# A change to a kernel

A Trainium2 kernel in raw Bass. Each change is traced through the code before it is run; then its result is given, and at the end why.

## The inputs

From the reference program:

~~~python
kernel_name = 'mk_audio_tower_d1_tok_audfeat256_r4_fd2af5'
~~~

The reference program's inputs, by name, type and shape:

~~~text
x: float32 [32, 750, 64]
L0_tok_w: float32 [5, 1, 64]
L0_tok_b: float32 [64]
L0_tok_gamma: float32 [64]
L0_tok_beta: float32 [64]
L0_tok_alpha: float32 [64]
L0_attn_f_in_w: float32 [256, 64]
L0_attn_f_conv_w: float32 [128, 4]
L0_attn_f_conv_b: float32 [128]
L0_attn_f_xproj_w: float32 [48, 128]
L0_attn_f_dt_w: float32 [128, 16]
L0_attn_f_dt_b: float32 [128]
L0_attn_f_A_log: float32 [128, 16]
L0_attn_f_D: float32 [128]
L0_attn_f_out_w: float32 [64, 128]
L0_attn_b_in_w: float32 [256, 64]
L0_attn_b_conv_w: float32 [128, 4]
L0_attn_b_conv_b: float32 [128]
L0_attn_b_xproj_w: float32 [48, 128]
L0_attn_b_dt_w: float32 [128, 16]
L0_attn_b_dt_b: float32 [128]
L0_attn_b_A_log: float32 [128, 16]
L0_attn_b_D: float32 [128]
L0_attn_b_out_w: float32 [64, 128]
L0_ffn_gate_w: float32 [64, 8]
L0_ffn_gate_b: float32 [8]
L0_ffn_W1: float32 [8, 64, 128]
L0_ffn_b1: float32 [8, 128]
L0_ffn_W2: float32 [8, 128, 64]
L0_ffn_b2: float32 [8, 64]
~~~

## The kernel

This version passes the check below. Parts that the changes do not touch are left out, as marked.

~~~python
from contextlib import ExitStack
import concourse.bass as bass
from concourse import mybir
ALU = mybir.AluOpType
ACT = mybir.ActivationFunctionType
AX = mybir.AxisListType
F32 = mybir.dt.float32
P = 128
CLIPS, TOKENS, CH = 32, 375, 64
PAIRS = CLIPS // 2
TAPS = 5
DIN, NSTATE, RANK, CTAPS = 128, 16, 16, 4
ND, NN = 32, 4
DG, NG = DIN // ND, NSTATE // NN
UNITS = 4
STEPS = UNITS * DG
EXPERTS, HID = 8, 128
AHEAD = 2
LOG_MARGIN = 2.0 ** -23
CHUNKS, CT = 3, 125
COLS = {}
for _name, _n in (("tok_w", TAPS), ("tok_b", 1), ("gamma", 1), ("beta", 1), ("alpha", 1), ("conv_b", 2), ("dt_b", 2),
                  ("D", 2), ("a_log", 2 * DG * NG), ("b1", EXPERTS), ("eps_clip", 1), ("eps_ln", 1), ("one", 1)):
    COLS[_name] = (sum(n for _, n in COLS.values()), _n)
NCOLS = sum(n for _, n in COLS.values())
def wait(eng, semaphore, count):
    if not isinstance(count, int) or count > 0:
        eng.wait_ge(semaphore, count)
def load_constants(nc, ctx, d):
    shapes = {
        "cols": [P, NCOLS], "ident": [P, P], "center": [P, P], "average": [P, P],
        "sel_d": [P, DG, P], "sum_n": [P, ND],
        "wz": [P, 2, DIN], "wbc": [P, 2, 2 * NSTATE], "wo": [P, 2, 2, P],
    }
    return {n: (ctx.enter_context(nc.sbuf_tensor("c_" + n, s, F32)), d[n]) for n, s in shapes.items()}
def token_phase(nc, c, h, w, d):
    with ExitStack() as ctx:
        def sb(name, shape, dt=F32):
            return ctx.enter_context(nc.sbuf_tensor(name, shape, dt))
        def sem(name):
            return ctx.enter_context(nc.semaphore(name))
        SLOTS = 4
        taps = ((1, 0), (0, 1), (1, 1), (0, 2), (1, 2))
        PE_TAPS = 3
# ... lines 45 to 59 left out
        ps_conv = ctx.enter_context(nc.psum_tensor("ps_conv", [P, 2, 512], F32))
        ps_stat = ctx.enter_context(nc.psum_tensor("ps_stat", [P, 2, 512], F32))
        ps_wdt = ctx.enter_context(nc.psum_tensor("ps_wdt", [P, 2, 512], F32))
# ... lines 63 to 83 left out
        late = [(wx, d["wx"]), (conv_rep, d["conv_rep"]), (xdt, d["xdt"]), (dtw, d["dtw"])]
        def col(name, k=0, rows=P):
            at = COLS[name][0] + k
            return c["cols"][0][0:rows, at:at + 1]
        block = ctx.enter_context(nc.Block())
        @block.sync
        def _(sp):
            for name in ("cols", "ident"):
                t, src = c[name]
                sp.dma_start(t[:], src).then_inc(consts_in, 16)
            def load_x(pair, k):
                sp.dma_start(x[:, k, :, 1:TOKENS + 1], d["x"][pair]).then_inc(x_in[k], 16)
            sp.wait_ge(x_zeroed, 1)
            for k in range(SLOTS):
                load_x(k, k)
            with sp.Fori(1, PAIRS // SLOTS) as i:
                for k in range(SLOTS):
                    pair = SLOTS * i + k
                    sp.wait_ge(tap_added, 2 * (pair - SLOTS) + 2)
                    load_x(pair, k)
        @block.scalar
        def _(act):
# ... lines 106 to 110 left out
            for name in ("wz", "wbc", "wo", "sel_d", "sum_n"):
                t, src = c[name]
                act.dma_start(t[:], src).then_inc(weights_in, 16)
            act.preload_act_table_set("natural_log_exp_and_others")
            act.sem_inc(slot_free, 2)
            act.wait_ge(consts_in, 64)
# ... lines 117 to 160 left out
        def _(v):
            v.memset(x[:, :, :, 0:TOKENS + 2:TOKENS + 1], 0.0).then_inc(x_zeroed, 1)
            v.wait_ge(consts_in, 64)
            for t in range(PE_TAPS):
                v.tensor_scalar(tap[:, t, :], c["ident"][0][:], col("tok_w", t), None, ALU.mult).then_inc(taps_made, 1)
            with v.Fori(0, PAIRS // SLOTS) as i:
                for k in range(SLOTS):
                    n = SLOTS * i + k
                    v.wait_ge(slot_free, n + 3)
                    for t in range(PE_TAPS, TAPS):
                        parity, at = taps[t]
                        v.scalar_tensor_tensor(h[:, n, :], x[:, k, parity, at:at + TOKENS], col("tok_w", t), h[:, n, :],
                                               ALU.mult, ALU.add).then_inc(tap_added, 1)
                        v.wait_ge(tap_added, 2 * n + t - PE_TAPS + 1)
                    v.bn_stats(stats[:, n, :], h[:, n, :]).then_inc(stat_done, 1)
# ... lines 176 to 181 left out
            v.wait_ge(dve, 1)
            v.scalar_tensor_tensor(dev[:], ps_stat[:, 0, 0:PAIRS], -1.0, mean[:], ALU.mult, ALU.add).then_inc(dve, 1)
            v.wait_ge(dve, 2)
            v.tensor_tensor(dev2[:], dev[:], dev[:], ALU.mult).then_inc(dve, 1)
            v.wait_ge(dve, 3)
            v.tensor_tensor(dev2[:], dev2[:], mv[:, :, 1], ALU.add).then_inc(dve, 1)
            v.wait_ge(rstd_steps, 2)
            v.tensor_scalar(scale[:], scale[:], col("gamma"), None, ALU.mult).then_inc(dve, 1)
            v.wait_ge(dve, 5)
            v.scalar_tensor_tensor(shift[:], ps_stat[:, 0, 0:PAIRS], -1.0, scale[:], ALU.mult, ALU.mult).then_inc(dve, 1)
            v.wait_ge(dve, 6)
            v.tensor_scalar(shift[:], shift[:], col("beta"), None, ALU.add).then_inc(dve, 1)
            with v.Fori(0, PAIRS // 2) as i:
                for k in range(2):
                    n = 2 * i + k
                    tile = h[:, n, :]
                    v.wait_ge(normal, n + 1)
                    v.tensor_scalar(neg[:, k, :], tile, 0.0, col("alpha"), ALU.min, ALU.mult).then_inc(neg_made, 1)
                    v.wait_ge(neg_made, n + 1)
                    v.scalar_tensor_tensor(tile, tile, 0.0, neg[:, k, :], ALU.max, ALU.add).then_inc(h_done, 1)
            v.wait_ge(h_done, PAIRS)
        @block.gpsimd
        def _(g):
            g.wait_ge(weights_in, 144)
            for r in range(2):
                src = wx[:, r, :].unsqueeze(1).to_broadcast([P, 2, DIN])
                g.tensor_tensor(w["wk"][:, r, :, :], src, conv_rep[:, r, :, :], ALU.mult).then_inc(pool_weights, 1)
            g.wait_ge(consts_in, 64)
            for r in range(2):
                g.tensor_scalar(w["skip"][:, r, :], c["ident"][0][:], col("D", r), None, ALU.mult).then_inc(pool_weights, 1)
            g.wait_ge(act_weights, 1)
            g.tensor_scalar(w["decay"][:, 1, :], w["decay"][:, 0, :], -1.0, None, ALU.mult).then_inc(pool_weights, 1)
            g.wait_ge(pool_weights, 5)
def col2(c, name):
    at, n = COLS[name]
    return c["cols"][0][:, at:at + n]
def stage_jobs(s, has_next, has_before):
    jobs = []
    if has_next:
        jobs += {0: ["cen"], 1: ["var"], 3: ["x0", "z0"], 4: ["x1", "z1"], 5: ["x2", "z2"], 6: ["x3", "z3"],
                 7: ["dt0", "dt1"], 8: ["dt2", "dt3"], 9: ["bc0"], 10: ["bc1"], 11: ["bc2"], 12: ["bc3"]}.get(s, [])
    if s == 2 and has_before:
        jobs.append("out1")
    if s == 11:
        jobs.append("out0")
    return jobs
def pair_jobs(has_next, has_before):
    return [j for s in range(STEPS) for j in stage_jobs(s, has_next, has_before)]
PROLOGUE = [j for j in pair_jobs(True, False) if j != "out0"]
N_PRO, N_FIRST, N_MID = len(PROLOGUE), len(pair_jobs(True, False)), len(pair_jobs(True, True))
class Jobs:
    def __init__(self, names, base, parity):
        self.names, self.base, self.parity = names, base, parity
    def number(self, job):
        return self.base + self.names.index(job)
    def bank(self, job):
        return (self.parity + self.names.index(job)) % 2
def jobs_of(pair, has_next, has_before):
    assert N_MID % 2 == 0
    if not has_before:
        return Jobs(pair_jobs(has_next, False), N_PRO, N_PRO % 2)
    return Jobs(pair_jobs(has_next, True), N_PRO + N_FIRST + N_MID * (pair - 1), (N_PRO + N_FIRST) % 2)
PROLOGUE_JOBS = Jobs(PROLOGUE, 0, 0)
_before_tail = N_PRO + N_FIRST + N_MID * (PAIRS - 2) + len(pair_jobs(False, True))
TAIL_JOBS = Jobs(["out1"], _before_tail, _before_tail % 2)
def mamba_phase(nc, c, h, w, bc_dram, dl_dram):
    with ExitStack() as ctx:
        def sb(name, shape, dt=F32):
            return ctx.enter_context(nc.sbuf_tensor(name, shape, dt))
        def ps(name, shape):
            return ctx.enter_context(nc.psum_tensor(name, shape, F32))
        def sem(name):
            return ctx.enter_context(nc.semaphore("m_" + name))
        T = TOKENS
        PAD = CTAPS - 1
# ... lines 257 to 260 left out
        two = sb("two", [P, 2, T + 2 * PAD])
        xs = sb("xs", [P, 2, UNITS, T])
        sz = sb("sz", [P, 2, UNITS, T])
        dl = sb("dl", [P, UNITS, T])
        du = sb("du", [P, 2, UNITS, T])
        pre = sb("pre", [P, UNITS, T])
        tmp = sb("tmp", [P, UNITS, T])
        bc = sb("bc", [2 * NSTATE, UNITS, T])
        brep = sb("brep", [P, 2, NG, T])
        crep = sb("crep", [P, 2, NG, T])
        drep = sb("drep", [P, 2, DG, T])
        dec = sb("dec", [P, 4, NG * T + 1])
        st = sb("st", [P, 4, NG, T])
        yz = sb("yz", [P, 2, T])
        res = sb("res", [P, 2, T])
        ps_du = ps("ps_du", [P, 2, 512])
        ps_y = ps("ps_y", [P, 512])
        ps_job = ps("ps_job", [P, 2, 512])
        ps_b = ps("ps_b", [P, 3 * 512])
        zeroed = sem("zeroed")
        job_ready = sem("job_ready")
# ... lines 282 to 294 left out
        d_in = [sem("d_in0"), sem("d_in1")]
        b_in = [sem("b_in0"), sem("b_in1")]
        c_in = [sem("c_in0"), sem("c_in1")]
        du_rep = sem("du_rep")
        decay_ready = sem("decay_ready")
        drive_ready = sem("drive_ready")
        state_ready = sem("state_ready")
        weighted = sem("weighted")
        summed = sem("summed")
        gated = sem("gated")
        added = sem("added")
        def const(name):
            return c[name][0]
        def col(name, k=0):
            at = COLS[name][0] + k
            return c["cols"][0][:, at:at + 1]
        def decay_col(r, g, n):
            at = r * DG * NG + g * NG + n
            return w["decay"][:, 1, at:at + 1]
        def seg(r):
            return slice(1, T) if r == 0 else slice(0, T - 1)
        def arrivals(q, u):
            return 64 * (UNITS // 2 * q + u // 2 + 1)
        def run_pairs(prologue, pair_body, tail, engine):
            prologue()
            pair_body(0, 0, jobs_of(0, True, False), True, False)
            with engine.Fori(0, (PAIRS - 2) // 2) as i:
                for k in range(2):
                    q = 2 * i + 1 + k
                    pair_body(q, (1 + k) % 2, jobs_of(q, True, True), True, True)
            q = PAIRS - 1
            pair_body(q, q % 2, jobs_of(q, False, True), False, True)
            tail()
        block = ctx.enter_context(nc.Block())
        flat = "p a b -> p (a b)"
        @block.sync
        def _(sp):
            def stack(q):
                sp.wait_ge(un_ready, q + 1)
                for b in range(2):
                    rows = un[CH * b:CH * b + CH]
                    sp.dma_start(two[0:CH, b, :], rows).then_inc(two_in, 16)
                    sp.dma_start(two[CH:P, b, 0:T + 2 * PAD - 2], rows[:, 2:]).then_inc(two_in, 16)
            def write(q, k):
                sp.wait_ge(dl_ready, q + 1)
                sp.dma_start(dl_dram[k], dl[:]).then_inc(dl_out, 16)
                sp.wait_ge(job_taken, job_numbers(q).number("bc3") + 1)
                sp.dma_start(bc_dram[k], bc[:]).then_inc(bc_out, 16)
            numbers = {}
            def job_numbers(q):
                return numbers["of"]
            def read_delta(q, k, u):
                if u == 0:
                    sp.wait_ge(dl_out, 16 * (q + 1))
                wait(sp, decay_ready, DG * (UNITS * q + u - 1))
                for n in range(NN):
                    rows = slice(ND * n, ND * n + ND)
                    sp.dma_start(drep[rows, u % 2], dl_dram[k, :, u, :].rearrange("(g d) t -> d g t", g=DG))\
                      .then_inc(d_in[u % 2], 16)
            def read_states(q, k, u, first, buf, arrived, used):
                if u == 0:
                    sp.wait_ge(bc_out, 16 * (q + 1))
                wait(sp, used, DG * (UNITS * q + u - 1))
                for n in range(NN):
                    src = bc_dram[k, first + n:first + NSTATE:NN, u, :].unsqueeze(0).to_broadcast([ND, NG, T])
                    sp.dma_start(buf[ND * n:ND * n + ND, u % 2], src).then_inc(arrived[u % 2], 16)
            def read_b(q, k, u):
                read_states(q, k, u, 0, brep, b_in, drive_ready)
            def read_c(q, k, u):
                read_states(q, k, u, NSTATE, crep, c_in, weighted)
            def prologue():
                numbers["of"] = PROLOGUE_JOBS
                stack(0)
                write(0, 0)
                for read in (read_delta, read_b, read_c):
                    read(0, 0, 0)
            def pair_body(q, k, jobs, has_next, has_before):
                numbers["of"] = jobs
                read_delta(q, k, 1)
                read_b(q, k, 1)
                if has_next:
                    stack(q + 1)
                read_c(q, k, 1)
                for u in (2, 3):
                    for read in (read_delta, read_b, read_c):
                        read(q, k, u)
                if has_next:
                    write(q + 1, 1 - k)
                    for read in (read_delta, read_b, read_c):
                        read(q + 1, 1 - k, 0)
            run_pairs(prologue, pair_body, lambda: None, sp)
        @block.tensor
        def _(pe):
            def project(jobs, name, q, kq):
                kind, u = name[:-1], ord(name[-1]) - ord("0")
                b, r = u // 2, u % 2
                if name == "var":
                    pe.wait_ge(sq_ready, q + 1)
                elif kind in ("x", "z"):
                    pe.wait_ge(two_in, 64 * (q + 1))
                elif kind in ("dt", "bc"):
                    pe.wait_ge(silu_ready, 2 * q + 1)
                elif kind == "out":
                    b = u
                    pe.wait_ge(gated, UNITS * q + 2 * b + 2)
                wait(pe, job_taken, jobs.number(name) - 1)
                out = ps_job[:, jobs.bank(name), 0:T]
                if name == "cen":
                    products = [(const("center")[:], h[:, q, :])]
                elif name == "var":
                    products = [(const("average")[:], sq[:])]
                elif kind == "x":
                    starts = (0, 1) if r == 0 else (PAD + 1, PAD)
                    products = [(w["wk"][:, r, i, :], two[:, b, at:at + T]) for i, at in enumerate(starts)]
                elif kind == "z":
                    products = [(const("wz")[:, r, :], two[:, b, PAD:PAD + T])]
                elif kind == "dt":
                    products = [(w["wdt"][:, r, :], xs[:, kq, u, :])]
                elif kind == "bc":
                    out = out[0:2 * NSTATE]
                    products = [(const("wbc")[:, r, :], xs[:, kq, u, :])]
                else:
                    products = [(const("wo")[:, r, b, :], yz[:, r, :]) for r in range(2)]
                for i, (weight, moving) in enumerate(products):
                    mm = pe.matmul(out, weight, moving, start=(i == 0), stop=(i == len(products) - 1))
                mm.then_inc(job_ready, 1)
            def replicate_du(step, q, k, s):
                u, g = divmod(s, DG)
                pe.wait_ge(du_ready, q + 1)
                wait(pe, drive_ready, step - 1)
                pe.matmul(ps_du[:, s % 2, 0:T], const("sel_d")[:, g, :], du[:, k, u, :], start=True,
                          stop=True).then_inc(du_rep, 1)
            def sum_states(step, unit, k, s):
                u, g = divmod(s, DG)
                if g == 1:
                    wait(pe, gated, unit)
                    pe.matmul(ps_y[:, 0:T], w["skip"][:, u % 2, :], xs[:, k, u, :], start=True, stop=False,
                              skip_group_check=True)
                pe.wait_ge(weighted, step + 1)
                for n in range(NG):
                    for back in (1, 0):
                        rows = slice(ND * (g - back), ND * (g - back) + ND)
                        mm = pe.matmul(ps_y[rows, 0:T], const("sum_n")[:], st[:, (s - back) % 4, n, :], start=False,
                                       stop=(n == NG - 1), skip_group_check=True)
                mm.then_inc(summed, 2)
            def prologue():
                pe.wait_ge(zeroed, 1)
                for name in PROLOGUE:
                    project(PROLOGUE_JOBS, name, 0, 0)
                replicate_du(0, 0, 0, 0)
            def pair_body(q, k, jobs, has_next, has_before):
                for s in range(STEPS):
                    step = STEPS * q + s
                    if s + 1 < STEPS:
                        replicate_du(step + 1, q, k, s + 1)
                    elif has_next:
                        replicate_du(step + 1, q + 1, 1 - k, 0)
                    for name in stage_jobs(s, has_next, has_before):
                        if name == "out1":
                            project(jobs, name, q - 1, None)
                        elif name == "out0":
                            project(jobs, name, q, None)
                        else:
                            project(jobs, name, q + 1, 1 - k)
                    if s > 1 and s % 2 == 1:
                        sum_states(step - 2, UNITS * q + (s - 2) // DG, k, s - 2)
                    elif s == 1 and has_before:
                        sum_states(step - 2, UNITS * q - 1, 1 - k, STEPS - 1)
            def tail():
                q = PAIRS - 1
                sum_states(STEPS * q + STEPS - 1, UNITS * q + UNITS - 1, q % 2, STEPS - 1)
                project(TAIL_JOBS, "out1", q, None)
            run_pairs(prologue, pair_body, tail, pe)
        @block.scalar
        def _(act):
            def take(jobs, name, out, func=ACT.Copy, bias=None):
                act.wait_ge(job_ready, jobs.number(name) + 1)
                bank = ps_job[0:out.shape[0], jobs.bank(name), 0:T]
                if bias is None:
                    act.activation(out, bank, func).then_inc(job_taken, 1)
                else:
                    act.activation(out, bank, func, bias=bias).then_inc(job_taken, 1)
            def do_job(jobs, name, q, k):
                kind, u = name[:-1], ord(name[-1]) - ord("0")
                if name == "cen":
                    take(jobs, name, cen[:])
                    act.wait_ge(job_taken, jobs.number(name) + 1)
                    act.activation(sq[:], cen[:], ACT.Square).then_inc(sq_ready, 1)
                elif name == "var":
                    take(jobs, name, sq[:], ACT.Ln, col("eps_ln"))
                    act.wait_ge(job_taken, jobs.number(name) + 1)
                    act.activation(rstd[:], sq[:], ACT.Exp, scale=-0.5).then_inc(rstd_ready, 1)
                elif kind == "x":
                    take(jobs, name, xs[:, k, u, :], ACT.Identity, col("conv_b", u % 2))
                elif kind == "z":
                    if u == 0:
                        wait(act, gated, UNITS * (q - 1))
                    take(jobs, name, sz[:, k, u, :])
                elif kind == "dt":
                    take(jobs, name, pre[:, u, :], ACT.Identity, col("dt_b", u % 2))
                elif kind == "bc":
                    if u == 0:
                        wait(act, bc_out, 16 * q)
                    take(jobs, name, bc[:, u, :])
                elif kind == "out":
                    wait(act, added, 2 * q + u - 1)
                    take(jobs, name, res[:, u, :])
            def silus(jobs, k):
                act.preload_act_table_set("silu_and_others")
                act.wait_ge(job_taken, jobs.number("z3") + 1)
                for t in (xs, sz):
                    act.activation(t[:, k], t[:, k], ACT.Silu).then_inc(silu_ready, 1)
                act.preload_act_table_set("natural_log_exp_and_others")
            def softplus_steps(jobs, q, k):
                act.wait_ge(job_taken, jobs.number("dt3") + 1)
                act.activation(tmp[:], pre[:], ACT.Abs).then_inc(softplus, 1)
                act.wait_ge(softplus, 3 * q + 1)
                act.activation(tmp[:], tmp[:], ACT.Exp, scale=-1.0).then_inc(softplus, 1)
                act.wait_ge(softplus, 3 * q + 2)
                act.activation(du[:, k], tmp[:], ACT.Square).then_inc(square_ready, 1)
                wait(act, dl_out, 16 * q)
                act.activation(dl[:], tmp[:], ACT.Ln, bias=col("one")).then_inc(softplus, 1)
            def decays(step, q, s):
                u, g = divmod(s, DG)
                r = u % 2
                act.wait_ge(d_in[u % 2], arrivals(q, u))
                wait(act, state_ready, step - 3)
                for n in range(NG):
                    ins = act.activation(dec[:, s % 4, n * T + 1:n * T + T], drep[:, u % 2, g, seg(r)], ACT.Exp,
                                         scale=decay_col(r, g, n))
                ins.then_inc(decay_ready, 1)
            def prologue():
                act.preload_act_table_set("natural_log_exp_and_others")
                for name in PROLOGUE:
                    do_job(PROLOGUE_JOBS, name, 0, 0)
                    if name == "z3":
                        silus(PROLOGUE_JOBS, 0)
                    if name == "dt3":
                        softplus_steps(PROLOGUE_JOBS, 0, 0)
                act.wait_ge(zeroed, 1)
                for s in range(AHEAD):
                    decays(s, 0, s)
            def pair_body(q, k, jobs, has_next, has_before):
                for s in range(STEPS):
                    step = STEPS * q + s
                    if s + AHEAD < STEPS:
                        decays(step + AHEAD, q, s + AHEAD)
                    elif has_next:
                        decays(step + AHEAD, q + 1, s + AHEAD - STEPS)
                    for name in stage_jobs(s, has_next, has_before):
                        if name == "out1":
                            do_job(jobs, name, q - 1, None)
                        elif name == "out0":
                            do_job(jobs, name, q, None)
                        else:
                            do_job(jobs, name, q + 1, 1 - k)
                    if has_next and s == 6:
                        silus(jobs, 1 - k)
                    if has_next and s == 8:
                        softplus_steps(jobs, q + 1, 1 - k)
            def tail():
                do_job(TAIL_JOBS, "out1", PAIRS - 1, None)
            run_pairs(prologue, pair_body, tail, act)
        @block.vector
        def _(v):
            def normalize(q):
                v.wait_ge(rstd_ready, q + 1)
                wait(v, two_in, 64 * q)
                v.tensor_tensor(un[:, PAD:PAD + T], cen[:], rstd[:], ALU.mult).then_inc(un_ready, 1)
            def delta(q, k):
                d_, p_ = dl[:].rearrange(flat), tmp[:].rearrange(flat)
                v.wait_ge(softplus, 3 * q + 3)
                v.wait_ge(square_ready, q + 1)
                v.scalar_tensor_tensor(p_, du[:, k].rearrange(flat), -0.5, p_, ALU.mult, ALU.add).then_inc(delta_step, 1)
                v.wait_ge(delta_step, 2 * q + 1)
                v.scalar_tensor_tensor(d_, d_, -LOG_MARGIN, p_, ALU.add, ALU.max).then_inc(delta_step, 1)
                v.wait_ge(delta_step, 2 * q + 2)
                v.scalar_tensor_tensor(d_, pre[:].rearrange(flat), 0.0, d_, ALU.max, ALU.add).then_inc(dl_ready, 1)
            def scan(step, q, s):
                u, g = divmod(s, DG)
                r = u % 2
                v.wait_ge(du_rep, step + 1)
                if g == 0:
                    v.wait_ge(b_in[u % 2], arrivals(q, u))
                wait(v, state_ready, step)
                drive = ps_b[:, 0:NG * T]
                v.tensor_tensor(drive.rearrange("p (a b) -> p a b", a=NG),
                                ps_du[:, s % 2, 0:T].unsqueeze(1).to_broadcast([P, NG, T]),
                                brep[:, u % 2], ALU.mult).then_inc(drive_ready, 1)
                v.wait_ge(drive_ready, step + 1)
                v.wait_ge(decay_ready, step + 1)
                wait(v, summed, step - 3)
                order = slice(None) if r == 0 else slice(None, None, -1)
                v.tensor_tensor_scan(st[:, s % 4].rearrange(flat)[:, order], dec[:, s % 4, r:r + NG * T][:, order],
                                     drive[:, order], 0.0, ALU.mult, ALU.add).then_inc(state_ready, 1)
            def gate(unit, k, u, last_read):
                v.wait_ge(summed, DG * unit + DG)
                if last_read is not None:
                    v.wait_ge(job_ready, last_read)
                v.tensor_tensor(yz[:, u % 2, :], ps_y[:, 0:T], sz[:, k, u, :], ALU.mult).then_inc(gated, 1)
            def prologue():
                v.memset(dec[:, :, 0:NG * T + 1:T], 0.0)
                v.memset(un[:, 0:PAD], 0.0)
                v.memset(un[:, PAD + T:], 0.0).then_inc(zeroed, 1)
                v.wait_ge(zeroed, 1)
                normalize(0)
                delta(0, 0)
            def pair_body(q, k, jobs, has_next, has_before):
                for s in range(STEPS):
                    step = STEPS * q + s
                    u = s // DG
                    scan(step, q, s)
                    if s % DG == 1:
                        if u > 0:
                            read = {1: "out1" if has_before else None, 3: "out0"}.get(u)
                            gate(UNITS * q + u - 1, k, u - 1, None if read is None else jobs.number(read) + 1)
                        elif has_before:
                            gate(UNITS * q - 1, 1 - k, UNITS - 1, None)
                    if has_next and s == 1:
                        normalize(q + 1)
                    if has_next and s == 11:
                        delta(q + 1, 1 - k)
            def tail():
                q = PAIRS - 1
                gate(UNITS * q + UNITS - 1, q % 2, UNITS - 1, None)
            run_pairs(prologue, pair_body, tail, v)
        @block.gpsimd
        def _(g):
            def drive_input(q, k):
                g.wait_ge(dl_ready, q + 1)
                g.wait_ge(silu_ready, 2 * q + 1)
                g.tensor_tensor(du[:, k], dl[:], xs[:, k], ALU.mult).then_inc(du_ready, 1)
            def weight_states(step, q, s):
                u = s // DG
                g.wait_ge(c_in[u % 2], arrivals(q, u))
                g.wait_ge(state_ready, step + 1)
                g.tensor_tensor(st[:, s % 4], st[:, s % 4], crep[:, u % 2], ALU.mult).then_inc(weighted, 1)
            def add(q, b):
                g.tensor_tensor(h[:, q, :], h[:, q, :], res[:, b, :], ALU.add).then_inc(added, 1)
            def prologue():
                drive_input(0, 0)
            def pair_body(q, k, jobs, has_next, has_before):
                for s in range(STEPS):
                    b = {3: 1 if has_before else None, 12: 0}.get(s)
                    if b is not None:
                        g.wait_ge(job_taken, jobs.number(f"out{b}") + 1)
                    weight_states(STEPS * q + s, q, s)
                    if b is not None:
                        add(q - b, b)
                    if has_next and s == 11:
                        drive_input(q + 1, 1 - k)
            def tail():
                g.wait_ge(job_taken, TAIL_JOBS.base + 1)
                add(PAIRS - 1, 1)
                g.wait_ge(added, 2 * PAIRS)
            run_pairs(prologue, pair_body, tail, g)
def expert_phase(nc, c, h, d, out):
    with ExitStack() as ctx:
        def sb(name, shape):
            return ctx.enter_context(nc.sbuf_tensor(name, shape, F32))
        def ps(name, shape):
            return ctx.enter_context(nc.psum_tensor(name, shape, F32))
        def sem(name):
            return ctx.enter_context(nc.semaphore("e_" + name))
        T, E, R = TOKENS, EXPERTS, 2 * CHUNKS
        w1 = sb("w1", [P, 2, E, HID])
        w2 = sb("w2", [HID, E, CH])
        b2 = sb("b2", [R * E, R * CH])
        gate_w = sb("gate_w", [P, 2, E])
# ... lines 664 to 713 left out
        def const(name):
            return c[name][0]
        def col(name, k=0):
            at = COLS[name][0] + k
            return c["cols"][0][:, at:at + 1]
        GATE_STEPS = 17
        AFTER = ({1: (0,), 4: (1,), 6: (2,)}, {2: (0,1,2)})
        def run_pairs(prologue, pair_body, tail, engine):
            def body(q, k, turn, ahead=2, has_before=True):
                pair_body(q, k, ahead > 0, ahead > 1, has_before, turn)
            prologue()
            body(0, 0, 0, has_before=False)
            with engine.Fori(0, (PAIRS - 4) // 2) as i:
                for k in range(2):
                    body(2 * i + 1 + k, (1 + k) % 2, i + 1)
            for q in range(PAIRS - 3, PAIRS):
                body(q, q % 2, (q + 1) // 2, PAIRS - 1 - q)
            tail()
        block = ctx.enter_context(nc.Block())
        loads = [(w1, "w1"), (w2, "w2"), (b2, "b2"), (gate_w, "gate_w"), (gate_b, "gate_b"), (rank, "rank")]
        @block.sync
        def _(sp):
            for t, name in loads:
                sp.dma_start(t[:], d[name]).then_inc(loaded, 16)
            def prologue():
                pass
            def pair_body(q, k, has_next, has_two, has_before, turn):
                if has_before:
                    store(q - 1, 1 - k)
            def store(q, k):
                sp.wait_ge(finished, q + 1)
                for b in range(2):
                    sp.dma_start(out[2 * q + b].rearrange("(p c) n -> p c n", c=CHUNKS),
                                 tok[:, k, CHUNKS * b:CHUNKS * b + CHUNKS, :]).then_inc(stored[k], 16)
            run_pairs(prologue, pair_body, lambda: store(PAIRS - 1, (PAIRS - 1) % 2), sp)
            for k in range(2):
                sp.wait_ge(stored[k], 16 * 2 * (PAIRS // 2))
        @block.tensor
        def _(pe):
            def center(q):
                wait(pe, cen_taken, q)
                wait(pe, cwt_taken, q - 1)
                pe.matmul(ps_n[:, 0:T], const("center")[:], h[:, q, :], start=True, stop=True).then_inc(cen_ready, 1)
            def variance(q):
                pe.wait_ge(sq_ready, q + 1)
                pe.wait_ge(cen_taken, q + 1)
                pe.matmul(ps_n[:, 0:T], const("average")[:], sq[:], start=True, stop=True).then_inc(var_ready, 1)
            def logits(q, k):
                pe.wait_ge(un_ready, q + 1)
                wait(pe, shifted, q)
                wait(pe, base_taken, q - 1)
                for b in range(2):
                    for ch in range(CHUNKS):
                        at = (b * CHUNKS + ch) * E
                        mm = pe.matmul(ps_logits[:, at:at + E], un[:, k, ch:T:CHUNKS], gate_w[:, b, :], start=True, stop=True)
                mm.then_inc(logits_ready, 1)
            def turn_weights(q, k):
                pe.wait_ge(cw_ready, q + 1)
                pe.matmul(ps_cwt, cw[:, k].rearrange("p a b -> p (a b)"), const("ident")[0:CT, 0:CT],
                          start=True, stop=True).then_inc(cwt_ready, 1)
            def base(q, with_next):
                pe.wait_ge(shifted, q + 1 + with_next)
                pe.wait_ge(cwt_taken, q + 1)
                pe.wait_ge(hc_ready, q + 1)
                wait(pe, base_taken, q)
                pe.matmul(ps_t[0:CT, 0:R * CH], cwt[:], b2[:], start=True, stop=False, skip_group_check=True)
                rows = ps_t[0:CT, 0:R * CH].rearrange("p (b c n) -> p b c n", b=2, c=CHUNKS)
                for ch in range(CHUNKS):
                    mm = pe.matmul(rows[:, :, ch, :], hc[:, ch:T:CHUNKS], const("ident")[:], start=False,
                                   stop=(ch == CHUNKS - 1), skip_group_check=True)
                mm.then_inc(base_ready, 1)
            def hidden(q, k, b, e):
                n = (2 * q + b) * E + e
                wait(pe, hid_taken, n - 3)
                pe.matmul(ps_h[:, e % 4, 0:T], w1[:, b, e, :], un[:, k, :], start=True, stop=True).then_inc(hid_ready, 1)
            def experts_out(q, b, ch):
                n = (2 * q + b) * CHUNKS + ch
                pe.wait_ge(hid_taken, (2 * q + b) * E + E)
                wait(pe, out_taken, n - 1)
                for e in range(E):
                    mm = pe.matmul(ps_e[0:CT, (b * CHUNKS + ch) % 2, e * CH:e * CH + CH], act_h[:, b, e, ch:T:CHUNKS],
                                   w2[:, e, :], start=True, stop=True)
                mm.then_inc(out_ready, 1)
            def prologue():
                pe.wait_ge(loaded, 16 * len(loads))
                center(0)
                variance(0)
                logits(0, 0)
                center(1)
                variance(1)
            def pair_body(q, k, has_next, has_two, has_before, turn):
                for b in range(2):
                    for e in range(E):
                        hidden(q, k, b, e)
                        if b or has_before:
                            for ch in AFTER[b].get(e, ()):
                                experts_out(q if b else q - 1, 1 - b, ch)
                        if has_next and (b, e) == (0, 2):
                            logits(q + 1, 1 - k)
# ... lines 813 to 820 left out
            def tail():
                for ch in range(CHUNKS):
                    experts_out(PAIRS - 1, 1, ch)
            run_pairs(prologue, pair_body, tail, pe)
        @block.scalar
        def _(act):
            def squares(q):
                act.wait_ge(cen_ready, q + 1)
                wait(act, un_ready, q)
                act.activation(cen[:], ps_n[:, 0:T], ACT.Copy).then_inc(cen_taken, 1)
                act.wait_ge(cen_taken, q + 1)
                wait(act, rstd_ready, q)
                act.activation(sq[:], cen[:], ACT.Square).then_inc(sq_ready, 1)
            def inverse_deviation(q):
                act.wait_ge(var_ready, q + 1)
                act.activation(sq[:], ps_n[:, 0:T], ACT.Ln, bias=col("eps_ln")).then_inc(var_taken, 1)
                act.wait_ge(var_taken, q + 1)
                act.activation(rstd[:], sq[:], ACT.Exp, scale=-0.5).then_inc(rstd_ready, 1)
            def exps(q):
                act.wait_ge(shifted, q + 1)
                act.activation(pr[:], lg[:], ACT.Exp).then_inc(exps_ready, 1)
            def natural_window(q, with_exps=True, with_deviation=True):
                act.preload_act_table_set("natural_log_exp_and_others")
                if with_deviation:
                    inverse_deviation(q + 1)
                if with_exps:
                    exps(q)
                act.preload_act_table_set("gelu_and_others")
            def take_cwt(q):
                act.wait_ge(cwt_ready, q + 1)
                wait(act, base_ready, q)
                act.activation(cwt[:], ps_cwt, ACT.Copy).then_inc(cwt_taken, 1)
            def take_base(q, k):
                act.wait_ge(base_ready, q + 1)
                act.activation(tok[:, k].rearrange("p a b -> p (a b)"), ps_t[0:CT, 0:R * CH], ACT.Copy)\
                   .then_inc(base_taken, 1)
            def gelu(q, b, e):
                n = (2 * q + b) * E + e
                act.wait_ge(hid_ready, n + 1)
                if e == 0:
                    wait(act, out_ready, (2 * q + b - 1) * CHUNKS)
                act.activation(act_h[:, b, e, :], ps_h[:, e % 4, 0:T], ACT.Gelu, bias=col("b1", e)).then_inc(hid_taken, 1)
            def prologue():
                act.preload_act_table_set("natural_log_exp_and_others")
                squares(0)
                inverse_deviation(0)
                squares(1)
                natural_window(0)
            def pair_body(q, k, has_next, has_two, has_before, turn):
                for b in range(2):
                    for e in range(E):
# ... lines 872 to 878 left out
                        if (b, e) == (0, 7):
                            wait(act, stored[k], 2 * 16 * (turn - k))
                            take_base(q, k)
            run_pairs(prologue, pair_body, lambda: None, act)
        @block.vector
        def _(v):
            def normalize(q, k):
                v.wait_ge(rstd_ready, q + 1)
                wait(v, hid_ready, 2 * E * (q - 1))
                v.tensor_tensor(un[:, k, :], cen[:], rstd[:], ALU.mult).then_inc(un_ready, 1)
            def wide(t):
                return t[:].unsqueeze(2).to_broadcast([CT, R, E])
            class Chain:
                def __init__(self, q):
                    self.count = GATE_STEPS * q
                def then(self, ins):
                    ins.then_inc(dve, 1)
                    self.count = self.count + 1
                    v.wait_ge(dve, self.count)
            def shift_logits(q):
                v.wait_ge(logits_ready, q + 1)
                wait(v, exps_ready, q)
                ch = Chain(q)
                ch.then(v.tensor_tensor(lg[:], ps_logits.rearrange("p (a b) -> p a b", a=R), gate_b[0:CT],
                                        ALU.add))
                ch.then(v.tensor_reduce(mx[:], lg[:], AX.X, ALU.max))
                v.tensor_tensor(lg[:], lg[:], wide(mx), ALU.subtract).then_inc(shifted, 1)
                return ch
            def choose(q, k, ch):
                v.wait_ge(exps_ready, q + 1)
                ch.then(v.tensor_reduce(mx[:], pr[:], AX.X, ALU.add))
                ch.then(v.reciprocal(mx[:], mx[:]))
                ch.then(v.tensor_tensor(pr[:], pr[:], wide(mx), ALU.mult))
                ch.then(v.tensor_reduce(mx[:], pr[:], AX.X, ALU.max))
                ch.then(v.tensor_tensor(hit[:], pr[:], wide(mx), ALU.is_equal))
                ch.then(v.tensor_tensor(hit[:], hit[:], rank[0:CT], ALU.mult))
                ch.then(v.tensor_reduce(mx[:], hit[:], AX.X, ALU.max))
                ch.then(v.tensor_tensor(one1[:], hit[:], wide(mx), ALU.is_equal))
                ch.then(v.scalar_tensor_tensor(one2[:], one1[:], -2.0, pr[:], ALU.mult, ALU.add))
                ch.then(v.tensor_reduce(mx[:], one2[:], AX.X, ALU.max))
                ch.then(v.tensor_tensor(hit[:], one2[:], wide(mx), ALU.is_equal))
                ch.then(v.tensor_tensor(hit[:], hit[:], rank[0:CT], ALU.mult))
                ch.then(v.tensor_reduce(mx[:], hit[:], AX.X, ALU.max))
                ch.then(v.tensor_tensor(one2[:], hit[:], wide(mx), ALU.is_equal))
                ch.then(v.tensor_tensor(one1[:], one1[:], one2[:], ALU.add))
                v.tensor_tensor(cw[:, k], pr[:], one1[:], ALU.mult).then_inc(cw_ready, 1)
            def take_chunk(q, k, b, ch):
                n = (2 * q + b) * CHUNKS + ch
                row = b * CHUNKS + ch
                v.wait_ge(out_ready, n + 1)
                v.tensor_tensor(prod[:, row % 2], ps_e[0:CT, row % 2, :].rearrange("p (e n) -> p e n", e=E),
                                cw[:, k, row, :].unsqueeze(2).to_broadcast([CT, E, CH]), ALU.mult).then_inc(out_taken, 1)
                v.wait_ge(out_taken, n + 1)
                v.tensor_reduce(red[:, k, row, :], prod[:, row % 2].rearrange("p e n -> p n e"), AX.X, ALU.add)\
                 .then_inc(reduced, 1)
            def finish(q, k):
                v.wait_ge(reduced, R * (q + 1))
                v.wait_ge(base_taken, q + 1)
                v.tensor_tensor(tok[:, k], tok[:, k], red[:, k], ALU.add).then_inc(finished, 1)
            def prologue():
                v.wait_ge(loaded, 16 * len(loads))
                normalize(0, 0)
                choose(0, 0, shift_logits(0))
            def pair_body(q, k, has_next, has_two, has_before, turn):
                chain = None
                for b in range(2):
                    for e in range(E):
                        if b or has_before:
                            for ch in AFTER[b].get(e, ()):
                                take_chunk(q if b else q - 1, k if b else 1 - k, 1 - b, ch)
                        if has_before and (b, e) == (0, 7):
                            finish(q - 1, 1 - k)
# ... lines 951 to 956 left out
            def tail():
                for ch in range(CHUNKS):
                    take_chunk(PAIRS - 1, (PAIRS - 1) % 2, 1, ch)
                finish(PAIRS - 1, (PAIRS - 1) % 2)
            run_pairs(prologue, pair_body, tail, v)
        @block.gpsimd
        def _(g):
            def copy_h(q):
                wait(g, base_ready, q)
                g.tensor_copy(hc[:], h[:, q, :]).then_inc(hc_ready, 1)
            run_pairs(lambda: copy_h(0), lambda q, k, n, n2, b, t: copy_h(q + 1) if n else None, lambda: None, g)
def build(nc, d, out, scratch):
    with ExitStack() as ctx:
        c = load_constants(nc, ctx, d)
        h = ctx.enter_context(nc.sbuf_tensor("h", [P, PAIRS, TOKENS], F32))
        with ExitStack() as own:
            w = {n: own.enter_context(nc.sbuf_tensor("w_" + n, s, dt)) for n, s, dt in (
                ("decay", [P, 2, 2 * DG * NG], F32), ("wk", [P, 2, 2, DIN], F32), ("skip", [P, 2, P], F32),
                ("wdt", [P, 2, DIN], F32))}
            token_phase(nc, c, h, w, d)
            mamba_phase(nc, c, h, w, scratch[0], scratch[1])
        expert_phase(nc, c, h, d, out)
# ... lines 979 to 983 left out
    def put(name, value, k=0):
        value = np.asarray(value)
        value = value.reshape(P, -1)
        at = COLS[name][0] + k
        cols[:, at:at + value.shape[1]] = value
# ... lines 989 to 1020 left out
        rows = slice(CH * b, CH * b + CH)
# ... lines 1022 to 1041 left out
def kernel(**inputs):
# ... lines 1043 to 1047 left out
    d = {n: nc.dram_tensor("in_" + n, a.shape, F32, kind="ExternalInput").ap() for n, a in arrays.items()}
    out = nc.dram_tensor("out", (CLIPS, TOKENS, CH), F32, kind="ExternalOutput").ap()
    scratch = [nc.dram_tensor(n, (2, rows, UNITS, TOKENS), F32, kind="Internal").ap()
# ... lines 1051 to 1055 left out
~~~

## The check

Each version is built for the chip and then run in the instruction-level simulator with its race detector on. The run must end, and the outputs must be finite and agree with the reference within bounds. A version can fail by a data race, a semaphore race, a deadlock, NaN or inf, wrong values, a read of memory that it has not written, or a refusal by the build. The simulator fills memory that was never written with NaN and refuses most reads of bytes that still belong to an earlier tile. The race detector takes semaphore waits and drains, with what follows from them, as order. Queue order serves between TensorE's matmuls and transposes, except in the row-tile case below; on another engine it does not order a compute instruction's write after an earlier compute instruction's read, whatever the distance. It also counts as data races, when nothing orders them, two engines on one PSUM bank and 32-partition quadrant, reads included; two matmuls from different row tiles of one tiling mode into one bank and quadrant; and two Pool instructions in which different Q7 cores both read or both write the same 16 partitions, the cores being counted from each operand's start partition. A wait on an engine's compute instruction covers its earlier compute instructions. Most reads of SBUF or PSUM bytes last written under another tensor's name are refused, padding included.

## Change 1, to the kernel above

~~~diff
--- before.py
+++ after.py
@@ -351,17 +351,17 @@
                     rows = slice(ND * n, ND * n + ND)
                     sp.dma_start(drep[rows, u % 2], dl_dram[k, :, u, :].rearrange("(g d) t -> d g t", g=DG))\
                       .then_inc(d_in[u % 2], 16)
-            def read_states(q, k, u, first, buf, arrived, used):
+            def read_states(q, k, u, first, buf, arrived, used, count):
+                wait(sp, used, count * DG * (UNITS * q + u - 1))
                 if u == 0:
                     sp.wait_ge(bc_out, 16 * (q + 1))
-                wait(sp, used, DG * (UNITS * q + u - 1))
                 for n in range(NN):
                     src = bc_dram[k, first + n:first + NSTATE:NN, u, :].unsqueeze(0).to_broadcast([ND, NG, T])
                     sp.dma_start(buf[ND * n:ND * n + ND, u % 2], src).then_inc(arrived[u % 2], 16)
             def read_b(q, k, u):
-                read_states(q, k, u, 0, brep, b_in, drive_ready)
+                read_states(q, k, u, 0, brep, b_in, drive_ready, 2)
             def read_c(q, k, u):
-                read_states(q, k, u, NSTATE, crep, c_in, weighted)
+                read_states(q, k, u, NSTATE, crep, c_in, weighted, 1)
             def prologue():
                 numbers["of"] = PROLOGUE_JOBS
                 stack(0)
@@ -421,7 +421,7 @@
             def replicate_du(step, q, k, s):
                 u, g = divmod(s, DG)
                 pe.wait_ge(du_ready, q + 1)
-                wait(pe, drive_ready, step - 1)
+                wait(pe, drive_ready, 2 * (step - 1))
                 pe.matmul(ps_du[:, s % 2, 0:T], const("sel_d")[:, g, :], du[:, k, u, :], start=True,
                           stop=True).then_inc(du_rep, 1)
             def sum_states(step, unit, k, s):
@@ -518,13 +518,12 @@
                 u, g = divmod(s, DG)
                 r = u % 2
                 act.wait_ge(d_in[u % 2], arrivals(q, u))
-                wait(act, state_ready, step - 3)
+                wait(act, state_ready, 2 * (step - 3))
                 for n in range(NG):
                     ins = act.activation(dec[:, s % 4, n * T + 1:n * T + T], drep[:, u % 2, g, seg(r)], ACT.Exp,
                                          scale=decay_col(r, g, n))
                 ins.then_inc(decay_ready, 1)
             def prologue():
-                act.preload_act_table_set("natural_log_exp_and_others")
                 for name in PROLOGUE:
                     do_job(PROLOGUE_JOBS, name, 0, 0)
                     if name == "z3":
@@ -576,17 +575,23 @@
                 v.wait_ge(du_rep, step + 1)
                 if g == 0:
                     v.wait_ge(b_in[u % 2], arrivals(q, u))
-                wait(v, state_ready, step)
-                drive = ps_b[:, 0:NG * T]
-                v.tensor_tensor(drive.rearrange("p (a b) -> p a b", a=NG),
-                                ps_du[:, s % 2, 0:T].unsqueeze(1).to_broadcast([P, NG, T]),
-                                brep[:, u % 2], ALU.mult).then_inc(drive_ready, 1)
-                v.wait_ge(drive_ready, step + 1)
+                half = NG // 2 * T
+                rows = "p (a b) -> p a b"
+                for i in range(2):
+                    wait(v, state_ready, 2 * step - 1 + i)
+                    part = slice(i * half, i * half + half)
+                    v.tensor_tensor(ps_b[:, part].rearrange(rows, b=T),
+                                    ps_du[:, s % 2, 0:T].unsqueeze(1).to_broadcast([P, NG // 2, T]),
+                                    brep[:, u % 2, NG // 2 * i:NG // 2 * i + NG // 2], ALU.mult).then_inc(drive_ready, 1)
                 v.wait_ge(decay_ready, step + 1)
                 wait(v, summed, step - 3)
-                order = slice(None) if r == 0 else slice(None, None, -1)
-                v.tensor_tensor_scan(st[:, s % 4].rearrange(flat)[:, order], dec[:, s % 4, r:r + NG * T][:, order],
-                                     drive[:, order], 0.0, ALU.mult, ALU.add).then_inc(state_ready, 1)
+                for i in range(2):
+                    v.wait_ge(drive_ready, 2 * step + 1 + i)
+                    part = slice(i * half, i * half + half)
+                    order = slice(None) if r == 0 else slice(None, None, -1)
+                    v.tensor_tensor_scan(st[:, s % 4].rearrange(flat)[:, part][:, order],
+                                         dec[:, s % 4, r + i * half:r + i * half + half][:, order],
+                                         ps_b[:, part][:, order], 0.0, ALU.mult, ALU.add).then_inc(state_ready, 1)
             def gate(unit, k, u, last_read):
                 v.wait_ge(summed, DG * unit + DG)
                 if last_read is not None:
@@ -627,7 +632,7 @@
             def weight_states(step, q, s):
                 u = s // DG
                 g.wait_ge(c_in[u % 2], arrivals(q, u))
-                g.wait_ge(state_ready, step + 1)
+                g.wait_ge(state_ready, 2 * step + 2)
                 g.tensor_tensor(st[:, s % 4], st[:, s % 4], crep[:, u % 2], ALU.mult).then_inc(weighted, 1)
             def add(q, b):
                 g.tensor_tensor(h[:, q, :], h[:, q, :], res[:, b, :], ALU.add).then_inc(added, 1)
~~~

### Trace

1. Hunks in order.
 - `read_states` gains `count` and waits on `used` before `bc_out`. `read_b` passes 2 with `drive_ready`, and `read_c` passes 1 with `weighted` (buffers `brep`, `crep`).
 - `replicate_du` waits `2 * (step - 1)` on `drive_ready` (`ps_du`).
 - `decays` waits `2 * (step - 3)` on `state_ready` (`dec`).
 - The scalar prologue of `mamba_phase` loses one `preload_act_table_set`.
 - `scan` makes two drive products and two scans per step over halves of `ps_b`, `dec` and `st`, with two increments each of `drive_ready` and `state_ready`.
 - `weight_states` waits `2 * step + 2` on `state_ready`.

2. Constants: ND = 32, so DG = 4. NG = 4, UNITS = 4, STEPS = 16, T = 375. `half = NG // 2 * T` = 750. After step n both counters stand at 2n + 2, and over 256 steps they end at 512. The unchanged `arrivals` already asks for up to 64 * 32 = 2048, so the size of the counts adds nothing new.

3. `brep` slot u % 2. The count is `2 * 4 * (4q + u - 1)`. For q=0: u=0 gives -8, skipped; u=1 gives 0, skipped; u=2 gives 8, so steps 0 to 3 have issued both products, and those steps are the readers of slot 0. For q=5, u=0: 8 * 19 = 152, i.e. 76 steps, covering unit 18, the last user of slot 0. For q=15, u=3: 8 * 62 = 496, so 248 steps and units 0 to 61; slot 1 was last read by unit 61. Exact in each case. `crep` keeps its factor of 1, and `weight_states` still has a single `.then_inc(weighted, 1)`.

4. Could moving `wait(sp, used, ...)` ahead of `bc_out` close a cycle? No DMA sits between the two waits, so SP must pass both before the same DMA in either order. The set of conditions is unchanged and no circle appears.

5. `ps_du` bank s % 2. `replicate_du` for step n overwrites the bank read by step n - 2. That step's second product raises `drive_ready` to 2(n-2)+2 = 2(n-1), the awaited value. n=1 asks 0; n=2 asks 2, both products of step 0; n=255 asks 508, both products of step 253. PE cannot write while the second half is still being multiplied.

6. `dec` slot s % 4. `decays` for step n replaces what step n - 4 read. Both scans of n - 4 give 2(n-4)+2 = 2(n-3). n=4 asks 2, n=100 asks 194, and n=255 asks 504. All are matched. `dec` has four slots, so step n's decay needs only step n - 4 finished, and Vector at step n never waits on a decay that waits on step n.

7. Drive writes. Step 0: counts -1 and 0 are both skipped. Step 1: i=0 waits 1, scan half 0 of step 0, the reader of columns 0:750; i=1 waits 2, scan half 1, the reader of 750:1500. Step 40: 79 and 80. Step 255: 509 and 510. Does the product for half 0 touch columns that scan half 1 may still be reading? The slices are 0:750 and 750:1500, disjoint in columns. They share bank 1 (512 to 1023), but both parties are VectorE, and outside TensorE a bank collision takes two engines. No other printed engine touches `ps_b`.

8. Scan reads. For step n, i=0 waits `drive_ready` 2n+1, reached by product 0; i=1 waits 2n+2, reached by product 1. The Trainium skill says the Vector DRAIN does not make a read after a write safe, so these waits are needed, and they are printed. Both increments come from Vector in issue order, so 2n+1 can be met only by product 0. Product 1 overlapping scan 0 is harmless, because their memory is disjoint.

9. Does cutting the recurrence at 750 change values? The memset zeroes `dec` columns 0, 375, 750, 1125 and 1500. Forward, r=0: half 0 reads 0:750, half 1 reads 750:1500, and its first coefficient is column 750, zero. The full scan also multiplied the old state by zero there, so restarting from 0.0 gives the same result. Backward, r=1: half 0 reads 1:751 reversed, starting at column 750, zero; half 1 reads 751:1501 reversed, starting at column 1500, zero. The width NG * T + 1 = 1501 holds the last index. In the backward case each half is reversed within itself, and output and drive share the same `part`, while the coefficient's slice starts one column later. The order of the halves no longer matters.

10. Shapes: `ps_b[:, part].rearrange(rows, b=T)` is [128, 2, 375]; the broadcast of `ps_du` is [128, 2, 375]; `brep[:, u % 2, 0:2]` and `2:4` are [128, 2, 375]. The product takes one PSUM input and one SBUF input, and so does the scan. The start at column 750 is byte 3000, a multiple of 4. All operands start at partition 0, so the quadrant warning for two SBUF inputs does not arise.

11. `st` slot s % 4. `wait(v, summed, step - 3)` precedes both scans. PE's `summed` follows `weighted`, so the Pool access and the matmuls of step n - 4 are finished. Pool then waits `2 * step + 2`, i.e. both halves of step n; at step 0 that is 2 and at step 255 it is 512. Product 0 of step n+1 may start before scan 1 of step n ends, but it writes no `st`. `du`, rewritten by ACT `Square`, relies on `state_ready` in `decays`, which still names completed whole steps.

12. Removed preload. The first job is `cen` with Copy, then Square; Ln and Exp follow. The Trainium skill says a back-end pass puts a load before every activation needing one, and the token phase already preloads "natural_log_exp_and_others". Token-phase lines 117 to 160 are left out, so whether another set is active at its end is not visible. No semaphore is tied to the removed line, and the later switches around `silus` remain.

13. Missed consumers? Printed waits on `drive_ready` are in `read_b`, `replicate_du` and `scan`; on `state_ready` in `decays`, `scan` and `weight_states`. Each is rescaled. `gate` uses `summed`, and `sum_states` uses `weighted`; neither changed rate.

14. Weighing: no printed place yields a race, a starvation or a changed value. The riskiest new access is product 0 of the next step overwriting `ps_b[:, 0:750]` while only one scan is known complete; `wait(v, state_ready, 2 * step - 1 + i)` closes it. The small remainder is the dropped table preload. The forecast is a pass.

Verdict before the run: it passes the check (chance of passing: 93 in 100).

### Result

The version passed the check.

## Why change 1 passed

A near version failed with a data race:

~~~text
RaceCondition: Single-core race (core 0)
WRITE(ps_b) without proper synchronization with prior op READ(ps_b) which is DVE instruction #116, but this WRITE is only synchronized with DVE instructions through #115.
Prior Instruction I-2670 : DVE TensorScalarPtr wait:S[m_decay_ready]>=1 out=[dt.float32@st_set:[[6000, 128], [1, 1500]]] in=[dt.float32@dec_set:[[6004, 128], [1, 1500]], 0, dt.float32@ps_b_set:[[1536, 128], [1, 1500]]] op0=AluOpType.mult reverse0=False op1=AluOpType.add reverse1=False apply_transpose=False is_tensor_scalar_addr=False is_scalar_tensor_tensor=True is_tensor_tensor_scan=True negate_second_output=False  update:S[m_state_ready]++1
[cut]
~~~

From that version to this one (the hunks that bear on the fault; 5 others are left out):

~~~diff
--- before.py
+++ after.py
@@ -577,14 +576,21 @@
                 if g == 0:
                     v.wait_ge(b_in[u % 2], arrivals(q, u))
-                drive = ps_b[:, 0:NG * T]
-                v.tensor_tensor(drive.rearrange("p (a b) -> p a b", a=NG),
-                                ps_du[:, s % 2, 0:T].unsqueeze(1).to_broadcast([P, NG, T]),
-                                brep[:, u % 2], ALU.mult).then_inc(drive_ready, 1)
-                v.wait_ge(drive_ready, step + 1)
+                half = NG // 2 * T
+                rows = "p (a b) -> p a b"
+                for i in range(2):
+                    wait(v, state_ready, 2 * step - 1 + i)
+                    part = slice(i * half, i * half + half)
+                    v.tensor_tensor(ps_b[:, part].rearrange(rows, b=T),
+                                    ps_du[:, s % 2, 0:T].unsqueeze(1).to_broadcast([P, NG // 2, T]),
+                                    brep[:, u % 2, NG // 2 * i:NG // 2 * i + NG // 2], ALU.mult).then_inc(drive_ready, 1)
                 v.wait_ge(decay_ready, step + 1)
                 wait(v, summed, step - 3)
-                order = slice(None) if r == 0 else slice(None, None, -1)
-                v.tensor_tensor_scan(st[:, s % 4].rearrange(flat)[:, order], dec[:, s % 4, r:r + NG * T][:, order],
-                                     drive[:, order], 0.0, ALU.mult, ALU.add).then_inc(state_ready, 1)
+                for i in range(2):
+                    v.wait_ge(drive_ready, 2 * step + 1 + i)
+                    part = slice(i * half, i * half + half)
+                    order = slice(None) if r == 0 else slice(None, None, -1)
+                    v.tensor_tensor_scan(st[:, s % 4].rearrange(flat)[:, part][:, order],
+                                         dec[:, s % 4, r + i * half:r + i * half + half][:, order],
+                                         ps_b[:, part][:, order], 0.0, ALU.mult, ALU.add).then_inc(state_ready, 1)
             def gate(unit, k, u, last_read):
                 v.wait_ge(summed, DG * unit + DG)
~~~

The easiest place to break is the drive buffer. `ps_b` has one slot, and each step's products overwrite columns that the previous step's scans read, all on Vector. The wait `wait(v, state_ready, 2 * step - 1 + i)` stands before each product. For step 1 it asks 1 and 2: scan 0 of step 0 has read columns 0:750, and scan 1 has read 750:1500, before either half is rewritten.

The near version had no such wait: it went from the `b_in` wait to one product over the whole of `ps_b[:, 0:NG * T]`. The message names the scan of `ps_b` that waits `S[m_decay_ready]>=1`, so that of step 0, as the prior read (#116). The write was ordered only through #115, likely step 0's product, covered by its own `drive_ready` wait. The writer is likely step 1's product; the message does not name it.

The deciding rule is the check's: outside TensorE, queue order does not put a compute instruction's write after an earlier compute instruction's read. In the kernel before the change `wait(v, state_ready, step)` gave the order. The skill measures stale same-engine reads after writes on Vector, but states nothing for this write after a read; the chip was not run.

The split keeps values because `dec` column 750 (forward half 1, backward half 0) and column 1500 are zero.

The trace in hindsight. The forecast was right. Step 7 decided it, with counts 1 and 2 at step 1 and 509 and 510 at step 255, and step 14 named the same line, whose absence the near version's message punishes. Recounted: `brep` waits 152 and 496, `ps_du` 508, `dec` 194 and 504, final counters 512. The pass settles for the simulator the doubt in step 12 about the dropped `preload_act_table_set`, which rested on left-out token-phase lines; on a chip it is not run.

To carry over. When one Vector write and scan over a single-slot buffer are split into halves, check that each half's write waits for the previous step's scan of that same half, and that every other wait on the doubled semaphores is rescaled.
